# A change to a kernel

A Trainium2 kernel in Tile for eight cores. Each change is traced through the code before it is run; then its result is given, and at the end why.

## The inputs

From the reference program:

~~~python
kernel_name = 'mk_macaron_d1_jaxref_r4_090946'
~~~

The reference program's inputs, by name, type and shape, before any split over the cores:

~~~text
L0_attn_x: bfloat16 [16, 512, 256]
L0_attn_Wq: bfloat16 [256, 256]
L0_attn_bq: bfloat16 [256]
L0_attn_Wk: bfloat16 [256, 256]
L0_attn_bk: bfloat16 [256]
L0_attn_Wv: bfloat16 [256, 256]
L0_attn_bv: bfloat16 [256]
L0_attn_Wf: bfloat16 [256, 256]
L0_attn_bf: bfloat16 [256]
L0_ffn_router_w: bfloat16 [256, 16]
L0_ffn_wg_r: bfloat16 [16, 256, 64]
L0_ffn_wu_r: bfloat16 [16, 256, 64]
L0_ffn_wd_r: bfloat16 [16, 64, 256]
L0_ffn_wg_s: bfloat16 [2, 256, 128]
L0_ffn_wu_s: bfloat16 [2, 256, 128]
L0_ffn_wd_s: bfloat16 [2, 128, 256]
~~~

## The kernel

This version passes the check below.

~~~python
import numpy as np
import concourse.bass as bass
import concourse.tile as tile
from concourse import mybir
from concourse.libnrt import ArmIdentity
from concourse.kernels.custom_comms.operand import get_peer_info
F32 = mybir.dt.float32
I32 = mybir.dt.int32
F16 = mybir.dt.float16
BF16 = mybir.dt.bfloat16
ALU = mybir.AluOpType
ACTF = mybir.ActivationFunctionType
AX = mybir.AxisListType
ENG = mybir.EngineType
NB = 2
NT = 4
D = 256
NE = 16
H = 16
HD = 16
EPS = 1e-5
def input_shard_spec():
    return {"L0_attn_x": (("core_a", "core_b", "hbm"), None, None)}
def _tables():
    base = 24.0 ** (1.0 / 8)
    slopes = (1.0 / base ** np.arange(1, 9, dtype=np.float32)).astype(np.float32)
    c = np.zeros((128, 2, 4, 512), np.float32)
    pos = np.arange(512, dtype=np.float32)
    tile_of = pos // 128
    upper = (pos % 128) >= 64
    for g in range(4):
        for h4 in range(4):
            h = g * 4 + h4
            fwd = h < 8
            s = 4.0 * float(slopes[h % 8]) * (1.0 if fwd else -1.0)
            hi = float(np.float16(s))
            lo = float(np.float16(s - hi))
            r = 32 * h4 + 16
            c[r, 0, g] = hi
            c[r + 1, 0, g] = lo
            c[r + 2, 0, g] = pos
            c[r + 3, 0, g] = pos
            c[r, 1, g] = pos
            c[r + 1, 1, g] = pos
            c[r + 2, 1, g] = -hi
            c[r + 3, 1, g] = -lo
            for kt in range(4):
                here = tile_of == kt
                qm = here & (~upper if fwd else upper)
                km = here & (upper if fwd else ~upper)
                c[r + 4 + kt, 0, g] = np.where(qm, -1600.0, 0.0)
                c[r + 4 + kt, 1, g] = np.where(km, 1.0, 0.0)
    return c.reshape(128, 4096).astype(np.float16)
def kernel(tc, ins, outs):
    nc = tc.nc
    x_in = ins["L0_attn_x"]
    out = outs[0]
    V, S, G, T = nc.vector, nc.scalar, nc.gpsimd, nc.tensor
    from contextlib import ExitStack
    with ExitStack() as es:
        ep = es.enter_context
        cp = ep(tc.sbuf_pool(name="const", bufs=1))
        wk = ep(tc.sbuf_pool(name="work", bufs=2))
        big = ep(tc.psum_pool(name="big", bufs=3))
        msc = ep(tc.psum_pool(name="msc", bufs=2))
        dr = ep(tc.tile_pool(name="dram", bufs=2, space=bass.MemoryType.DRAM))
        x_bf = cp.tile([128, NB, NT, D], BF16, name="x_bf")
        nc.sync.dma_start(out=x_bf[:, 0], in_=x_in[0].rearrange("(t p) d -> p t d", p=128))
        nc.sync.dma_start(out=x_bf[:, 1], in_=x_in[1].rearrange("(t p) d -> p t d", p=128))
        warm = cp.tile([128, 1], F32, name="warm")
        V.memset(warm[:], 0.0)
        S.activation(warm[:], warm[:], ACTF.Silu)
        const = nc.inline_tensor(_tables(), name="attn_tables")
        idc = nc.inline_tensor(np.eye(128, dtype=np.float16), name="ident_tab")
        identh = cp.tile([128, 128], F16, name="identh")
        nc.scalar.dma_start(out=identh[:], in_=idc[:])
        wr = cp.tile([128, 2, NE], BF16, name="wr")
        nc.scalar.dma_start(out=wr[:], in_=ins["L0_ffn_router_w"].rearrange("(k p) e -> p k e", p=128))
        idc32 = nc.inline_tensor(np.eye(128, dtype=np.float32), name="ident32_tab")
        identf = cp.tile([128, 128], F32, name="identf")
        nc.scalar.dma_start(out=identf[:], in_=idc32[:])
        selc = nc.inline_tensor(np.repeat(np.eye(16, dtype=np.float16), 64, axis=1), name="sel_tab")
        sel = cp.tile([16, 8, 128], F16, name="sel")
        nc.scalar.dma_start(out=sel[:].rearrange("e j m -> e (j m)"), in_=selc[:])
        wgs = cp.tile([128, 2, 2, 128], BF16, name="wgs")
        wus = cp.tile([128, 2, 2, 128], BF16, name="wus")
        for n in range(2):
            nc.sync.dma_start(out=wgs[:, :, n], in_=ins["L0_ffn_wg_s"][n].rearrange("(k p) m -> p k m", p=128))
            nc.sync.dma_start(out=wus[:, :, n], in_=ins["L0_ffn_wu_s"][n].rearrange("(k p) m -> p k m", p=128))
        wg = cp.tile([128, 2, NE, 64], BF16, name="wg")
        wu = cp.tile([128, 2, NE, 64], BF16, name="wu")
        for q in range(2):
            e0, e1 = 8 * q, 8 * q + 8
            for k in range(2):
                nc.sync.dma_start(out=wg[:, k, e0:e1], in_=ins["L0_ffn_wg_r"][e0:e1, k * 128:(k + 1) * 128].rearrange("e p m -> p e m"))
                nc.sync.dma_start(out=wu[:, k, e0:e1], in_=ins["L0_ffn_wu_r"][e0:e1, k * 128:(k + 1) * 128].rearrange("e p m -> p e m"))
        wds = cp.tile([128, 2, D], BF16, name="wds")
        nc.sync.dma_start(out=wds[:], in_=ins["L0_ffn_wd_s"].rearrange("n m d -> m n d"))
        wd = cp.tile([128, 8, D], BF16, name="wd")
        nc.sync.dma_start(out=wd[:], in_=ins["L0_ffn_wd_r"].rearrange("(j w) m d -> (w m) j d", w=2))
        bqk = cp.tile([128, 2, 4], BF16, name="bqk")
        G.memset(bqk[:], 0.0)
        wraw = cp.tile([128, 4, 2, D], BF16, name="wraw")
        for i, n in enumerate("qkvf"):
            nc.sync.dma_start(out=wraw[:, i], in_=ins["L0_attn_W" + n].rearrange("(k p) d -> p k d", p=128))
        for i, n in enumerate("qk"):
            src = ins["L0_attn_b" + n].rearrange("(g h d) -> h d g", g=4, h=4)
            for h4 in range(4):
                nc.sync.dma_start(out=bqk[32 * h4:32 * h4 + 16, i], in_=src[h4])
        bvf = cp.tile([1, 2, D], BF16, name="bvf")
        for i, n in enumerate("vf"):
            nc.sync.dma_start(out=bvf[:, i], in_=ins["L0_attn_b" + n].rearrange("(o d) -> o d", o=1))
        rzs = [cp.tile([128, 4, NT, 4], F32, name=f"rz{b}") for b in range(NB)]
        qks = [[cp.tile([128, 4, 512], F16, name=f"qk{i}{b}") for i in range(2)] for b in range(NB)]
        save = dr.tile([NB, 128, NT, D], F32, name="save", bufs=1)
        xr = [cp.tile([128, NT, D], F32, name=f"xr{b}") for b in range(NB)]
        vv = [cp.tile([128, NT, H, HD + 1], F16, name=f"vv{b}") for b in range(NB)]
        yb = [cp.tile([128, NT, D], BF16, name=f"yb{b}") for b in range(NB)]
        pieces = [(0, 0, 2), (0, 2, 4), (1, 0, 2), (1, 2, 4)]
        recv = [dr.tile([7, t1 - t0, 128, D], BF16, name=f"recv{n}", bufs=1) for n, (_, t0, t1) in enumerate(pieces)]
        def stats(srcs, s):
            n = NT * len(srcs)
            st = wk.tile([128, n, 6], F32, name="st" + s, bufs=1)
            mv = wk.tile([128, n, 2], F32, name="mv" + s, bufs=1)
            ve = wk.tile([128, n], F32, name="ve" + s, bufs=1)
            rs = wk.tile([128, n], F32, name="rs" + s, bufs=1)
            for t in range(n):
                V.bn_stats(st[:, t], srcs[t // NT][:, t % NT])
            for t in range(n):
                V.bn_aggr(mv[:, t], st[:, t])
            V.tensor_scalar_add(ve[:], mv[:, :, 1], EPS)
            nt = wk.tile([128, n], F32, name="nt" + s, bufs=1)
            V.tensor_scalar(rs[:].bitcast(I32), ve[:].bitcast(I32), -0.5, float(0x5F3759DF), op0=ALU.mult, op1=ALU.add)
            for _ in range(3):
                V.scalar_tensor_tensor(nt[:], rs[:], -0.5, rs[:], op0=ALU.mult, op1=ALU.mult)
                V.tensor_tensor(nt[:], nt[:], ve[:], op=ALU.mult)
                V.scalar_tensor_tensor(rs[:], nt[:], 1.5, rs[:], op0=ALU.add, op1=ALU.mult)
            return mv, rs
        def pre(fs, s):
            n = NT * len(fs)
            mv, rs = stats([f.src for f in fs], s)
            yield
            xls = []
            for f in fs:
                f.xh = wk.tile([128, 2, 512], F16, name=f"xt{f.b}", bufs=1)
                xls.append(wk.tile([128, 2, 512], F16, name="xl", bufs=2))
            for h in range(n // 2):
                f = fs[h // 2]
                o = 256 * (h % 2)
                ps = msc.tile([128, 2, 2, 128], F32, name="psr", tag="m", bufs=2)
                for i in range(2):
                    t = 2 * h + i
                    xn = wk.tile([128, D], F32, name="xn", bufs=4)
                    V.tensor_scalar(xn[:], f.src[:, t % NT], mv[:, t, 0:1], rs[:, t:t + 1], op0=ALU.subtract, op1=ALU.mult)
                    for k in range(2):
                        T.transpose(ps[:, k, i], xn[:, k * 128:(k + 1) * 128], identf[:])
                hv = f.xh[:, :, o:o + 256]
                pv = ps[:].rearrange("p k i n -> p k (i n)")
                S.copy(hv, pv)
                V.tensor_tensor(xls[h // 2][:, :, o:o + 256], pv, hv, op=ALU.subtract)
                yield
            pl = msc.tile([128, n, NE], F32, name="pl", tag="m", bufs=2)
            for t in range(n):
                m = 0
                for part in (fs[t // NT].xh, xls[t // NT]):
                    for k in range(2):
                        T.matmul(pl[:, t], part[:, k, t % NT * 128:(t % NT + 1) * 128], wr[:, k], start=(m == 0), stop=(m == 3))
                        m += 1
            shp = [128, n, NE]
            def tile(name, w=shp, dt=F32):
                return wk.tile(w, dt, name=f"{name}{n}", bufs=1 if n > NT else 2)
            lg = tile("lg")
            V.tensor_copy(lg[:], pl[:])
            top = tile("top", [128, n, 8])
            for t in range(n):
                V.max(top[:, t], lg[:, t])
            e = tile("e")
            V.tensor_tensor(e[:], lg[:], top[:, :, 0:1].to_broadcast(shp), op=ALU.subtract)
            S.activation(e[:], e[:], ACTF.Tanh, scale=0.5)
            mk = tile("mk")
            V.tensor_tensor(mk[:], lg[:], top[:, :, 1:2].to_broadcast(shp), op=ALU.is_ge)
            yield
            em = tile("em")
            V.tensor_scalar(em[:], e[:], -1.0, 1.0, op0=ALU.mult, op1=ALU.add)
            V.reciprocal(em[:], em[:])
            V.scalar_tensor_tensor(e[:], e[:], 1.0, em[:], op0=ALU.add, op1=ALU.mult)
            V.tensor_tensor(mk[:], mk[:], e[:], op=ALU.mult)
            ss = tile("ss", [128, n])
            dn = tile("dn", [128, n])
            V.reduce_sum(ss[:], e[:], axis=AX.X)
            V.reduce_sum(dn[:], mk[:], axis=AX.X)
            V.scalar_tensor_tensor(dn[:], ss[:], 1e-9, dn[:], op0=ALU.mult, op1=ALU.add)
            V.reciprocal(dn[:], dn[:])
            cm = tile("cm", shp, F16)
            fs[0].cmi = V.tensor_tensor(cm[:], mk[:], dn[:].unsqueeze(2).to_broadcast(shp), op=ALU.mult)
            yield
            for i, f in enumerate(fs):
                pc = msc.tile([16, NT * 128], F16, name="pc", tag="m", bufs=2)
                for t in range(NT):
                    T.transpose(pc[:, t * 128:(t + 1) * 128], cm[:, i * NT + t], identh[:])
                if f.ct is None:
                    f.ct = wk.tile([16, NT * 128], F16, name="ct" + s, bufs=2 if s == "x" else 1)
                ct = f.ct
                V.tensor_copy(ct[:], pc[:])
                cd = dr.tile([NE, NT * 128], F16, name="cd")
                nc.sync.dma_start(out=cd[:], in_=ct[:])
                if f.cb is None:
                    f.cb = wk.tile([128, 8, NT * 128], F16, name="cb")
                cv = cd[:].rearrange("(j w) n -> w j n", w=2)
                for w in range(2):
                    f.last = nc.sync.dma_start(out=f.cb[64 * w:64 * w + 64], in_=cv[w].partition_broadcast(64))
                yield
        class Ffn:
            def __init__(self, b, src, dst, silu, wide):
                self.b, self.src, self.dst, self.silu, self.wide = b, src, dst, silu, wide
                self.hp = {}
                self.hh = self.ct = self.cb = None
            def gu(self):
                if self.hh is None:
                    self.hh = wk.tile([128, 10, 512], F16, name="hh")
                hh = self.hh
                for j in range(10):
                    pr = big.tile([128, 2, 512], F32, name="pg", tag="sc", bufs=3)
                    pg = [pr[:, 0], pr[:, 1]]
                    for u in range(2):
                        for k in range(2):
                            if j < 2:
                                w = (wgs, wus)[u][:, k, j]
                            else:
                                w = (wg, wu)[u][:, k, 2 * (j - 2):2 * (j - 2) + 2].rearrange("p e m -> p (e m)")
                            T.matmul(pg[u], w, self.xh[:, k], start=(k == 0), stop=(k == 1))
                    th = wk.tile([128, 512], F32, name="th")
                    if self.silu:
                        S.activation(th[:], pg[0], ACTF.Silu)
                    else:
                        S.activation(th[:], pg[0], ACTF.Tanh, scale=0.5)
                        V.scalar_tensor_tensor(th[:], th[:], 1.0, pg[0], op0=ALU.add, op1=ALU.mult)
                    if j < 2:
                        V.tensor_tensor(hh[:, j], th[:], pg[1], op=ALU.mult)
                    else:
                        if j not in self.hp:
                            self.hp[j] = wk.tile([128, 512], F32, name="hp", bufs=14)
                        V.tensor_tensor(self.hp[j][:], th[:], pg[1], op=ALU.mult)
                    yield
            def scale(self, dve=()):
                for j in range(2, 10):
                    (V if j in dve else G).tensor_tensor(self.hh[:, j], self.hp[j][:], self.cb[:, j - 2], op=ALU.mult)
                    yield
            def down(self):
                for t in range(NT):
                    pd = msc.tile([128, 512], F32, name="pd", tag="m", bufs=2)
                    for j in range(10):
                        w = wds[:, j] if j < 2 else wd[:, j - 2]
                        T.matmul(pd[:, :D], self.hh[:, j, t * 128:(t + 1) * 128], w, start=(j == 0), stop=(j == 9))
                    V.scalar_tensor_tensor(
                        self.dst[:, t], pd[:, :D], 0.5 if self.silu else 0.25, self.src[:, t], op0=ALU.mult, op1=ALU.add)
                    yield
        def attn_out(b, ao):
            pt_ = msc.tile([128, 2, NT, 128], F16, name="pat", tag="m", bufs=2)
            for t in range(NT):
                for k in range(2):
                    T.transpose(pt_[:, k, t], ao[:, t, k * 128:(k + 1) * 128], identh[:])
            at = wk.tile([128, 2, 512], F16, name="at")
            S.copy(at[:].rearrange("p k n -> p (k n)"), pt_[:].rearrange("p k t n -> p (k t n)"))
            yield
            for t in range(NT):
                po = msc.tile([128, 512], F32, name="po", tag="m", bufs=2)
                for k in range(2):
                    T.matmul(po[:, :D], at[:, k, t * 128:(t + 1) * 128], wraw[:, 3, k], start=(k == 0), stop=False)
                T.matmul(po[:, :D], onesb[:], bvf[:, 1], start=False, stop=True)
                V.tensor_tensor(xr[b][:, t], po[:, :D], xr[b][:, t], op=ALU.add)
            yield
        def attn(b):
            mv, rs = stats([xr[b]], f"{b}")
            yield
            xh = wk.tile([128, 2, NT * 128], F16, name=f"xt{b}", bufs=1)
            hi = wk.tile([128, NT, D], F16, name="xh" + f"{b}", bufs=1)
            ps = msc.tile([128, NT, 2, 128], F16, name="pst", tag="m", bufs=2)
            for t in range(NT):
                V.tensor_scalar(hi[:, t], xr[b][:, t], mv[:, t, 0:1], rs[:, t:t + 1], op0=ALU.subtract, op1=ALU.mult)
                for k in range(2):
                    T.transpose(ps[:, t, k], hi[:, t, k * 128:(k + 1) * 128], identh[:])
            S.copy(xh[:].rearrange("p k (t n) -> p k t n", t=NT), ps[:].rearrange("p t k n -> p k t n"))
            yield
            qk = qks[b]
            nc.sync.dma_start(out=save[b], in_=xr[b][:])
            def proj(g, i):
                pq = msc.tile([128, 512], F32, name="pq", tag="m", bufs=2)
                for k in range(2):
                    T.matmul(pq[:], wqk[:, i, k, g].rearrange("p h d -> p (h d)"), xh[:, k], start=(k == 0), stop=(k == 1))
                V.scalar_tensor_tensor(qk[i][:, g], pq[:], bq32[:, i, g:g + 1], ctab[:, i, g], op0=ALU.add, op1=ALU.add)
            def vproj(h):
                pv = msc.tile([128, 2, D], F32, name="pv", tag="m", bufs=2)
                for i in range(2):
                    t = 2 * h + i
                    for k in range(2):
                        T.matmul(pv[:, i], xh[:, k, t * 128:(t + 1) * 128], wraw[:, 2, k], start=(k == 0), stop=False)
                    T.matmul(pv[:, i], onesb[:], bvf[:, 0], start=False, stop=True)
                S.copy(vv[b][:, 2 * h:2 * h + 2, :, 0:HD], pv[:].rearrange("p t (h d) -> p t h d", h=H))
            ao = wk.tile([128, NT, D], F16, name="ao")
            def scores(g):
                fwd = g < 2
                pts = [None] * NT
                for i, kts in enumerate(((0,), (1, 3), (2,)) if fwd else ((3,), (2, 0), (1,))):
                    spans = []
                    o = 0
                    for kt in kts:
                        n0 = kt * 128 if fwd else 0
                        n = 512 - kt * 128 if fwd else (kt + 1) * 128
                        spans.append((kt, o, n0, n))
                        o += n
                    pt = wk.tile([128, 4, o], BF16, name=f"pt{i}", bufs=3)
                    for hp in range(2):
                        sc = big.tile([128, 2, 512], F32, name="sc", tag="sc", bufs=3)
                        for kt, o0, n0, n in spans:
                            for h2 in range(2):
                                r = 32 * (hp * 2 + h2)
                                T.matmul(
                                    sc[:, h2, o0:o0 + n],
                                    qk[1][r:r + 32, g, kt * 128:(kt + 1) * 128],
                                    qk[0][r:r + 32, g, n0:n0 + n],
                                    start=True, stop=True,
                                )
                        S.activation(pt[:, 2 * hp:2 * hp + 2], sc[:, :, :o], ACTF.Exp, scale=0.25)
                        if hp:
                            for kt, o0, n0, n in spans:
                                dg = o0 if fwd else o0 + n - 128
                                G.affine_select(
                                    out=pt[:, :, dg:dg + 128], in_=pt[:, :, dg:dg + 128],
                                    compare_op=ALU.is_ge, fill=0.0, base=0,
                                    pattern=[[0, 4], [1 if fwd else -1, 128]],
                                    channel_multiplier=-1 if fwd else 1,
                                )
                                pts[kt] = (pt, n0 - o0)
                        yield pts
            def pv_(g, pts):
                fwd = g < 2
                pa = msc.tile([128, NT, 4, HD + 1], F32, name="pa", tag="m", bufs=2)
                for t in range(NT):
                    kts = list(range(t + 1)) if fwd else list(range(t, NT))
                    for h4 in range(4):
                        for i, kt in enumerate(kts):
                            pt, n0 = pts[kt]
                            T.matmul(
                                pa[:, t, h4], pt[:, h4, t * 128 - n0:t * 128 - n0 + 128], vv[b][:, kt, g * 4 + h4],
                                start=(i == 0), stop=(i == len(kts) - 1),
                            )
                rz = rzs[b][:, g]
                V.reciprocal(rz, pa[:, :, :, HD])
                V.tensor_tensor(
                    ao[:, :, g * 64:(g + 1) * 64].rearrange("p t (h d) -> p t h d", h=4),
                    pa[:, :, :, 0:HD], rz.unsqueeze(3).to_broadcast([128, NT, 4, HD]), op=ALU.mult,
                )
            proj(0, 0)
            proj(0, 1)
            yield
            prev = None
            for g in range(4):
                n = 0
                for cur in scores(g):
                    if n in (1, 2) and g < 3:
                        proj(g + 1, n - 1)
                    if n in (0, 3) and g == 0:
                        vproj(n // 3)
                    if n == 4 and prev is not None:
                        pv_(g - 1, prev)
                    n += 1
                    yield
                prev = cur
            yield
            pv_(3, prev)
            yield
            yield from attn_out(b, ao)
        def unsafe_rows():
            lim = wk.tile([128, 3, NB], F32, name="lim")
            for b in range(NB):
                v = rzs[b][:].rearrange("p g t h -> p (g t h)")
                V.reduce_max(lim[:, 0, b:b + 1], v, axis=AX.X)
                V.tensor_reduce(lim[:, 1, b:b + 1], v, axis=AX.X, op=ALU.min)
            V.tensor_scalar(lim[:, 0], lim[:, 0], 1e25, None, op0=ALU.is_gt)
            V.tensor_scalar(lim[:, 1], lim[:, 1], 1e-30, None, op0=ALU.is_lt)
            V.tensor_tensor(lim[:, 2], lim[:, 0], lim[:, 1], op=ALU.add)
            ones = wk.tile([128, 1], F32, name="ones")
            V.memset(ones[:], 1.0)
            pf = msc.tile([1, NB], F32, name="pf", tag="m", bufs=2)
            T.matmul(pf[:], ones[:], lim[:, 2], start=True, stop=True)
            cnt = wk.tile([1, 2], I32, name="cnt")
            with nc.allow_low_precision("row count"):
                V.reduce_sum(cnt[:, 0:1], pf[:], axis=AX.X)
            return nc.values_load(cnt[:, 0:1])
        def redo(b):
            nc.sync.dma_start(out=xr[b][:], in_=save[b])
            ao = wk.tile([128, NT, D], F16, name="ao")
            for h in range(H):
                g, r = h // 4, 32 * (h % 4)
                fwd = g < 2
                for t in range(NT):
                    k0, k1 = (0, (t + 1) * 128) if fwd else (t * 128, 512)
                    n = k1 - k0
                    ps = msc.tile([128, 512], F32, name="fs", tag="m", bufs=2)
                    T.matmul(ps[:, :n], qks[b][0][r:r + 32, g, t * 128:(t + 1) * 128], qks[b][1][r:r + 32, g, k0:k1], start=True, stop=True)
                    sf = wk.tile([128, 512], F32, name="th")
                    S.activation(sf[:, :n], ps[:, :n], ACTF.Copy, scale=0.25)
                    G.affine_select(
                        out=sf[:, :n], in_=sf[:, :n], compare_op=ALU.is_ge, fill=-1e30,
                        base=t * 128 - k0 if fwd else k0 - t * 128,
                        pattern=[[-1 if fwd else 1, n]], channel_multiplier=1 if fwd else -1,
                    )
                    nm = wk.tile([128, 1], F32, name="nm")
                    V.reduce_max(nm[:], sf[:, :n], axis=AX.X)
                    V.tensor_scalar_mul(nm[:], nm[:], -1.0)
                    pr = wk.tile([128, 512], F16, name="ctx")
                    S.activation(pr[:, :n], sf[:, :n], ACTF.Exp, bias=nm[:])
                    pp = msc.tile([128, 4, 128], F16, name="fp", tag="m", bufs=2)
                    for c in range(n // 128):
                        T.transpose(pp[:, c], pr[:, c * 128:(c + 1) * 128], identh[:])
                    pt = wk.tile([128, 4, 128], F16, name="pt2", bufs=3)
                    V.tensor_copy(pt[:, :n // 128], pp[:, :n // 128])
                    pa = msc.tile([128, HD + 1], F32, name="fa", tag="m", bufs=2)
                    for c in range(n // 128):
                        T.matmul(pa[:], pt[:, c], vv[b][:, k0 // 128 + c, h], start=(c == 0), stop=(c == n // 128 - 1))
                    rz = wk.tile([128, 1], F32, name="frz")
                    V.reciprocal(rz[:], pa[:, HD:HD + 1])
                    V.tensor_scalar(ao[:, t, h * HD:(h + 1) * HD], pa[:, 0:HD], rz[:], None, op0=ALU.mult)
            f = (e0, e1)[b]
            f.b = b
            run((attn_out(b, ao), ALL), (pre([f], f"{b}r"), ALL))
            gen = f.gu()
            f.hp = {}
            sc = f.scale()
            run((gen, 2), *[gen, sc] * 8)
            if b == 0:
                run((f.down(), ALL))
        def run(*steps):
            for st in steps:
                gen, n = st if isinstance(st, tuple) else (st, 1)
                for _ in range(n):
                    if next(gen, "end") == "end":
                        break
        ALL = 99
        f0 = Ffn(0, x_bf[:, 0], xr[0], True, True)
        f1 = Ffn(1, x_bf[:, 1], xr[1], True, True)
        p0, g0, g1 = pre([f0, f1], "x"), f0.gu(), f1.gu()
        s0, s1, d0, d1 = f0.scale((4, 6, 8)), f1.scale((4, 6, 8)), f0.down(), f1.down()
        run((p0, 7), (g0, 4), p0, g0, p0, (g0, ALL))
        with tc.issue_after(f0.last.ins):
            ctab = cp.tile([128, 2, 4, 512], F16, name="ctab")
            nc.sync.dma_start(out=ctab[:].rearrange("p i g n -> p (i g n)"), in_=const[:])
        for b in range(NB):
            G.memset(vv[b][:, :, :, HD:HD + 1], 1.0)
        onesb = cp.tile([1, 128], BF16, name="onesb")
        G.memset(onesb[:], 1.0)
        wqk = cp.tile([128, 2, 2, 4, 4, 32], BF16, name="wqk")
        G.memset(wqk[:], 0.0)
        for i in range(2):
            for k in range(2):
                G.tensor_copy(
                    wqk[:, i, k, :, :, 0:16],
                    wraw[:, i, k].rearrange("p (g h d) -> p g h d", g=4, h=4),
                )
        bq32 = cp.tile([128, 2, 4], F32, name="bq32")
        G.tensor_copy(bq32[:], bqk[:])
        run((s0, ALL), (g1, ALL), (s1, ALL))
        a0, a1 = attn(0), attn(1)
        run((d0, ALL), a0, (d1, 2), a0, (d1, 2), a0)
        run((a0, 6), (a1, 3), (a0, 18))
        e0 = Ffn(0, xr[0], yb[0], True, True)
        e1 = Ffn(1, xr[1], yb[1], True, True)
        p0, p1, g0, g1 = pre([e0], "0"), pre([e1], "1"), e0.gu(), e1.gu()
        s0, s1, d0, d1 = e0.scale(), e1.scale((8, 9)), e0.down(), e1.down()
        run((a0, 1), (a1, 2), a0, (a1, 2), a0, (a1, 2), a0)
        run(p0, (a1, 6), (p0, 2), (a1, 2), (p0, 2), (a1, 4), p0, (a1, 6))
        run((a1, 4))
        bad = unsafe_rows()
        run(p1)
        run((g0, 4), p1, (p1, 4), (g0, ALL), (s0, ALL))
        with tc.issue_after(e1.cmi.ins):
            run((g1, 2), *[g1, s1] * 8)
        run((d0, ALL))
        with tc.If(bad > 0):
            for b in range(NB):
                redo(b)
        where = {}
        for k in range(256):
            a = ArmIdentity(k, n=256)
            where[(k // 128, a.logical)] = a
        with tc.collective(replica_groups=[list(range(8))], shared_outs=[r[:] for r in recv], sems=len(pieces)) as cc:
            def collect(arm, n):
                b, t0, t1 = pieces[n]
                inc = 0
                for q in range(1, 8):
                    src = where[(int(arm) // 128, arm.logical + q)]
                    inc += get_peer_info(src.pa, arm.pa).peer_dma_mask.bit_count()
                cc.wait_inc(cc.sems[n], inc, acquire=[recv[n][:]])
                for q0, q1 in ((1, 5), (5, 8)):
                    nc.sync.dma_start(
                        out=out.rearrange("(q b) (t p) d -> b q t (p d)", b=NB, p=128)[b, q0:q1, t0:t1],
                        in_=recv[n][q0 - 1:q1 - 1].rearrange("q t p d -> q t (p d)"),
                    )
            for n, (b, t0, t1) in enumerate(pieces):
                if b:
                    run((d1, t1 - t0))
                nc.scalar.dma_start(out=out[b].rearrange("(t p) d -> p t d", p=128)[:, t0:t1], in_=yb[b][:, t0:t1])
                for arm in tc.SwitchCoreId([ENG.Pool, ENG.SP], n=256):
                    r = arm.logical % 8
                    if r:
                        dst = where[(int(arm) // 128, arm.logical - r)]
                        p = get_peer_info(arm.pa, dst.pa)
                        cc.remote_dma(
                            recv[n][r - 1].rearrange("t p d -> p t d"), yb[b][:, t0:t1], remote_sem=cc.sems[n],
                            pid=p.peer_pid, routing_id=p.peer_routing_id, dma_engine_mask=p.peer_dma_mask,
                        )
                    elif n == 0:
                        cc.wait_entry_barrier(synchronizes=[r[:] for r in recv])
                    else:
                        collect(arm, n - 1)
                        if n == len(pieces) - 1:
                            collect(arm, n)
~~~

## The check

Each version is built for the chip and then run in the instruction-level simulator with its race detector on. The run must end, and the outputs must be finite and agree with the reference within bounds. A version can fail by a data race, a semaphore race, a deadlock, NaN or inf, wrong values, a read of memory that it has not written, or a refusal by the build. The simulator fills memory that was never written with NaN and refuses most reads of bytes that still belong to an earlier tile. Tile gives a tile its slot at its first write; tiles of one tag take their slots in the order in which the code first writes them, while other ready work may be reordered; a deadlock over slots is found when the kernel is built.

## Change 1, to the kernel above

~~~diff
--- before.py
+++ after.py
@@ -79,9 +79,6 @@
         idc32 = nc.inline_tensor(np.eye(128, dtype=np.float32), name="ident32_tab")
         identf = cp.tile([128, 128], F32, name="identf")
         nc.scalar.dma_start(out=identf[:], in_=idc32[:])
-        selc = nc.inline_tensor(np.repeat(np.eye(16, dtype=np.float16), 64, axis=1), name="sel_tab")
-        sel = cp.tile([16, 8, 128], F16, name="sel")
-        nc.scalar.dma_start(out=sel[:].rearrange("e j m -> e (j m)"), in_=selc[:])
         wgs = cp.tile([128, 2, 2, 128], BF16, name="wgs")
         wus = cp.tile([128, 2, 2, 128], BF16, name="wus")
         for n in range(2):
@@ -426,11 +423,12 @@
             f.b = b
             run((attn_out(b, ao), ALL), (pre([f], f"{b}r"), ALL))
             gen = f.gu()
-            f.hp = {}
-            sc = f.scale()
-            run((gen, 2), *[gen, sc] * 8)
             if b == 0:
-                run((f.down(), ALL))
+                f.hp = {}
+                sc = f.scale()
+                run((gen, 2), *[gen, sc] * 8)
+            else:
+                run((gen, AHEAD))
         def run(*steps):
             for st in steps:
                 gen, n = st if isinstance(st, tuple) else (st, 1)
@@ -438,6 +436,7 @@
                     if next(gen, "end") == "end":
                         break
         ALL = 99
+        AHEAD = 3
         f0 = Ffn(0, x_bf[:, 0], xr[0], True, True)
         f1 = Ffn(1, x_bf[:, 1], xr[1], True, True)
         p0, g0, g1 = pre([f0, f1], "x"), f0.gu(), f1.gu()
@@ -475,8 +474,7 @@
         run(p1)
         run((g0, 4), p1, (p1, 4), (g0, ALL), (s0, ALL))
         with tc.issue_after(e1.cmi.ins):
-            run((g1, 2), *[g1, s1] * 8)
-        run((d0, ALL))
+            run((g1, AHEAD))
         with tc.If(bad > 0):
             for b in range(NB):
                 redo(b)
@@ -497,10 +495,14 @@
                         out=out.rearrange("(q b) (t p) d -> b q t (p d)", b=NB, p=128)[b, q0:q1, t0:t1],
                         in_=recv[n][q0 - 1:q1 - 1].rearrange("q t p d -> q t (p d)"),
                     )
+            def store(q, b, t0, t1):
+                q.dma_start(out=out[b].rearrange("(t p) d -> p t d", p=128)[:, t0:t1], in_=yb[b][:, t0:t1])
             for n, (b, t0, t1) in enumerate(pieces):
+                if n == 2:
+                    run(*[g1, s1] * 8)
+                run(((d0, d1)[b], t1 - t0))
                 if b:
-                    run((d1, t1 - t0))
-                nc.scalar.dma_start(out=out[b].rearrange("(t p) d -> p t d", p=128)[:, t0:t1], in_=yb[b][:, t0:t1])
+                    store(nc.scalar, b, t0, t1)
                 for arm in tc.SwitchCoreId([ENG.Pool, ENG.SP], n=256):
                     r = arm.logical % 8
                     if r:
@@ -516,3 +518,5 @@
                         collect(arm, n - 1)
                         if n == len(pieces) - 1:
                             collect(arm, n)
+                if b == 0:
+                    store(nc.sync, b, t0, t1)
~~~

### Trace

1. The diff in order.
 (a) `selc` and `sel` go, with one ACT-queue DMA.
 (b) In `redo`, `f.hp = {}`, `scale` and its interleaving run only for b = 0, and `f.down()` goes. For b = 1 only `(gen, AHEAD)` runs.
 (c) `AHEAD = 3`.
 (d) Before the `If`, `g1` runs three trips, `s1` none, and `d0` is no longer run.
 (e) `store` is a helper with a queue argument.
 (f) In the piece loop, n = 2 runs `*[g1, s1] * 8`, and every piece runs two trips of `d0` or `d1`. Batch 1 stores on ACT before the switch.
 (g) Batch 0 stores on SP after the switch.
 Tags touched: `hp` (14 slots), `hh`, `cb`, `xt1` (1 slot), `th`, PSUM `sc` and `m`.

2. `sel`: does any line still read it? `unsafe_rows`, `pre`, `attn` and `Ffn` use `identh`, `identf`, `wr` and `onesb`. Nothing names `sel`, so the removal only frees space.

3. Trip counts of `g1` and `s1`. The pre-`If` run makes j = 0, 1, 2: `hh[:, 0]`, `hh[:, 1]`, `hp[2]`. At n = 2 the first pair is `g1` j = 3 and `s1` j = 2, a middle pair is j = 6 and j = 5, and the seventh is j = 9 and j = 8. On the eighth, `g1` returns "end" and `s1` does j = 9. Every `hp[j]` is written before its scaling. Each `next` that ends only breaks its own inner loop. All ten slices of `hh` precede `d1`.

4. `hp` slots: can 14 run out? `e0` takes eight, freed by `(s0, ALL)` before the `If`. `e1` takes one before the `If`, `redo(0)` takes eight more, and `redo(1)` finds `2 in self.hp` and takes none. After the `If`, seven more are taken while `redo(0)`'s eight are already released by its scaling. The largest live set is nine, so no cycle over slots arises here.

5. `d0` after the `If`. It reads `e0.hh`, `xr[0]`, `wds` and `wd`. `hh` is guarded by `if self.hh is None`, so `redo(0)` writes the same tile that `g0` wrote. `xr[0]` is one tile from `cp`, and `yb[0]` is first written by `d0`. The two `hh` slots hold `e0.hh` and `e1.hh` to the end. Both branches leave `d0` a valid input.

6. Stores and sends. Piece 0 runs `d0` for t = 0, 1, piece 1 for t = 2, 3, and pieces 2 and 3 do the same for `d1`. Each `remote_dma` and each store follows the writes of its slice of `yb[b]` in the code, and Tile tracks those. The own-row store writes `out[b]`, whereas `collect` writes q from 1 to 7, so the DRAM ranges are disjoint. `cc.sems[n]` and the counts in `collect` are unchanged. The barrier remains in the n = 0 arm.

7. Engines of the moved work. `s1` puts j = 2..7 on `G`, reading `hp` and `cb` and writing `hh`, all SBUF, so the Trainium skill's rule that GpSimd cannot touch PSUM is kept. j = 8, 9 go to `V`, also SBUF. The `pg` and `pd` PSUM tiles come from their rotating tags. In code order Pool meets the sends of pieces 0 and 1 before this work; of the moved work those need only `d0`, which does not depend on `s1`, so no cycle appears.

8. Now the tiles that `g1` and `s1` read across the `If`. `s1` reads `self.cb`, guarded by `if f.cb is None`, hence one tile on both paths. It reads `self.hp[2]`, kept because `f.hp` is no longer cleared for b = 1. `self.hh` is guarded too. One operand remains: `T.matmul(pg[u], w, self.xh[:, k], ...)`. Which tile is `self.xh` when the trips for j = 3..9 are emitted?

9. `pre` has no guard: `f.xh = wk.tile([128, 2, 512], F16, name=f"xt{f.b}", bufs=1)`. `redo(1)` sets `f = e1` and runs `(pre([f], "1r"), ALL)`. This Python body runs while the kernel is built, whatever `bad` will be, so it rebinds `e1.xh` to a new tile. `g1` looks up `self.xh` at each trip, so j = 0, 1, 2 used the tile of `p1`, while j = 3..9 use the tile created inside the `If`.

10. Who writes that new tile? Only `S.copy(hv, pv)` of the redo's `pre`, inside `with tc.If(bad > 0)`. `bad` counts rows whose reciprocal sum is above 1e25 or below 1e-30, an escape path; with ordinary inputs it is 0 and the block is skipped. The `S.copy` then never executes, so the new tile has no write at run time.

11. Could the shared slot rescue the read? Tag `xt1` has one slot and one shape, so the new tile lies on the very bytes `p1` wrote, and those bytes hold the wanted values. They were, however, written under the earlier tile; by the emitted order the new tile takes the slot only at its first write. On the skipped path the bytes still belong to the earlier tile, and the check refuses such a read even when the numbers would be right. In the old code all ten trips of `g1` came before the `If`, so no trip after it read `xh`.

12. Taken path, for completeness: `redo(1)` rewrites the new `xh`, `hh[:, 0:2]`, `hp[2]` and `cb`, so j = 3..9 would be consistent there. The fault belongs to the path where `bad` is 0.

13. Weighing. Slots, trip counts, stores, semaphores and engine choices close. The open place is `self.xh` at j = 3, the first matmul of the n = 2 block, reading a tile whose only writer sits in a skipped branch. If ownership followed the address alone, the values would be right and the run would end well; that is the remaining chance of a pass. By the stated rule of the check, the forecast is a refused read of bytes belonging to an earlier tile.

Verdict before the run: it reads memory that it has not written, or goes out of bounds (chance of passing: 33 in 100).

### Result

The version read memory that it had not written, or went out of bounds.

~~~text
concourse.bass_interp.WorkerFailure: Worker process crashed during simulation: 1 (exit code 1), 2 (exit code 1), 3 (exit code 1), 4 (exit code 1), 5 (exit code 1), 6 (exit code 1), 7 (exit code 1), 8 (exit code 1)
Worker 1 raised RuntimeError: Attempt to read data for sbuf tensor xt1_5218 (id: 900) accessed memory that's potentially conflicting with
- xt1_1693 (line 142, id: 181)
(The other workers' errors are in this exception's `raised`, and on stderr.)
~~~

## Trying a fix

Steps 9 to 11 found this fault. Worker 1's xt1_5218 is the tile that `redo(1)` binds to `e1.xh`, and xt1_1693 is likely the one of `p1`. Both share tag `xt1`. A guard in `pre`, as for `cb`, keeps one tile on both paths.

~~~diff
--- before.py
+++ after.py
@@ -140,5 +140,6 @@
             xls = []
             for f in fs:
-                f.xh = wk.tile([128, 2, 512], F16, name=f"xt{f.b}", bufs=1)
+                if f.xh is None:
+                    f.xh = wk.tile([128, 2, 512], F16, name=f"xt{f.b}", bufs=1)
                 xls.append(wk.tile([128, 2, 512], F16, name="xl", bufs=2))
             for h in range(n // 2):
@@ -212,5 +213,5 @@
                 self.b, self.src, self.dst, self.silu, self.wide = b, src, dst, silu, wide
                 self.hp = {}
-                self.hh = self.ct = self.cb = None
+                self.hh = self.ct = self.cb = self.xh = None
             def gu(self):
                 if self.hh is None:
~~~

With the guard, `g1` at j = 3 to 9 reads the tile that `p1` wrote, and `redo(1)` overwrites that same tile only if its branch runs. No later tile takes `xt1`, so its one slot can stay held, and no space is added. `hh`, `cb` and `hp[2]` already live across the branch in this way. A fault in the moved sends or stores may still be hidden, but their counts and dependencies close. Chance of passing: 87 in 100.

The patched version passed the check.

The run confirms the guard and its initial value together; the patched version was not run on a chip. The patch removes the refused read: the later trips read a tile that `p1` has written whichever way the branch goes. On the skipped path they read the same bytes of the one `xt1` slot as before, so there the patch likely only quiets the check. It takes back no part of the change. No fault showed behind the first one in the moved sends and stores. With the check's inputs `bad` is likely 0, so the redo itself stays unproven.

## Why change 1 failed

For most reads, the check wants a tile written on the path that reads it; there, a second tile on the same bytes does not inherit the first one's writes. The rule is the check's: most reads of bytes that still belong to an earlier tile are refused, and this matmul's read of `self.xh` is one of them. Before the change every trip of `g1` stood ahead of the `If`, so the rebinding in `redo(1)` came too late to reach any read by `g1`.

On a chip the same slot would probably hold `p1`'s right values, since the skipped branch writes nothing and nothing else uses `xt1` after `p1`. The printed code points to a checker-only objection; not run.

The trace in hindsight. The forecast was right, and by the real cause; steps 8 to 11 decided it. Step 2 names `unsafe_rows` and `Ffn` among the users of `identh`, `identf`, `wr` and `onesb`; neither uses any of them, though nothing reads `sel`. Step 4's "The largest live set is nine" does not hold in code order: `redo(0)` holds one of its own at a time, because `run((gen, 2), *[gen, sc] * 8)` scales each tile right after the trip that writes it, and after the `If` at most two of `e1`'s are live. The largest set in code order is eight, as before `(s0, ALL)`. The conclusion that 14 slots suffice is unaffected. The result settles step 13's doubt: ownership goes by tile, not by address. The failing run showed nothing about the send and store order of step 6; the patched version passed with that order unchanged.

To carry over. When work of a Python generator is moved past a conditional block, list every attribute it looks up late and check whether tracing the block rebinds it to a tile written only inside that block.
